# Semaphore ordering in the pipelined windowed-attention projection and in the feed-forward output stage of a raw Bass language-model tower

A Trainium2 kernel in raw Bass, reviewed for correctness before it was run.

## The reference

~~~python
import numpy as np
import jax
import jax.numpy as jnp
def _softmax(x, axis=-1):
    return jax.nn.softmax(x, axis=axis)
def _gelu(x):
    return jax.nn.gelu(x, approximate=True)
def _silu(x):
    return jax.nn.silu(x)
def _sigmoid(x):
    return jax.nn.sigmoid(x)
def _layernorm(x, axis=-1, eps=1e-05):
    m = jnp.mean(x, axis=axis, keepdims=True)
    v = jnp.var(x, axis=axis, keepdims=True)
    return (x - m) / jnp.sqrt(v + eps)
def _scatter_add(tgt, idx, src, axis=0):
    return tgt.at[idx].add(src)
def _segment_sum(src, seg, n):
    return jax.ops.segment_sum(src, seg, n)
kernel_name = 'mk_lm_tower_d2_tok_ids256_r4_8c5da0'
def setup_inputs(seed: int=0):
    np.random.seed(seed)
    _w = jnp.asarray
    def _rec_inputs():
        import jax
        import jax.numpy as jnp
        _rk = jax.random.key(seed)
        x = jax.random.randint(jax.random.fold_in(_rk, 1), (32, 512), 0, 12564, jnp.int32)
        return x
    x = _rec_inputs()
    def _L0_tok_setup():
        import jax, jax.numpy as jnp
        import numpy as np
        VOCAB, N_TURNS, OUT_DIM, POLY_DEG = (50257, 4, 64, 4)
        key = jax.random.key(seed)
        k1, k2, k3 = jax.random.split(key, 3)
        token_ids = jax.random.randint(k1, (16, 1024), 0, VOCAB)
        turns = jax.random.normal(k2, (VOCAB, N_TURNS), dtype=jnp.float32) * 3.0
        poly_coeffs = jax.random.normal(k3, (N_TURNS, POLY_DEG + 1, OUT_DIM), dtype=jnp.float32) * 0.01
        return {'token_ids': token_ids, 'turns': turns, 'poly_coeffs': poly_coeffs}
    _L0_tok_all = _L0_tok_setup()
    _L0_tok_in = {k: v for k, v in _L0_tok_all.items() if k in ('turns', 'poly_coeffs')}
    del _L0_tok_all
    def _L0_attn_setup():
        import jax, jax.numpy as jnp
        import numpy as np
        STD = 0.02
        key = jax.random.key(seed)
        k1, k2, k3 = jax.random.split(key, 3)
        b, n_t, n, n_h = (2, 512, 64, 8)
        r_prime = jax.random.normal(k1, (b, n_t, n), dtype=jnp.float32)
        Q = STD * jax.random.normal(k2, (n_h, n, n), dtype=jnp.float32)
        E = STD * jax.random.normal(k3, (n_h, n, n), dtype=jnp.float32)
        return {'r_prime': r_prime, 'Q': Q, 'E': E}
    _L0_attn_all = _L0_attn_setup()
    _L0_attn_in = {k: v for k, v in _L0_attn_all.items() if k in ('Q', 'E')}
    del _L0_attn_all
    def _L0_ffn_setup():
        import jax, jax.numpy as jnp
        import numpy as np
        E = 8
        K = 2
        D = 64
        H = 128
        DOUT = 64
        EPS = 1e-05
        key = jax.random.key(seed)
        ks = jax.random.split(key, 9)
        s = 0.02
        return {'x': jax.random.normal(ks[0], (4, 2048, D), jnp.float32), 'gamma': 1.0 + 0.05 * jax.random.normal(ks[1], (D,), jnp.float32), 'beta': 0.05 * jax.random.normal(ks[2], (D,), jnp.float32), 'Wr': 0.01 * jax.random.normal(ks[3], (D, E), jnp.float32), 'br': jnp.zeros((E,), jnp.float32), 'W1': s * jax.random.normal(ks[4], (E, D, H), jnp.float32), 'b1': s * jax.random.normal(ks[5], (E, H), jnp.float32), 'W2': s * jax.random.normal(ks[6], (E, H, DOUT), jnp.float32), 'b2': s * jax.random.normal(ks[7], (E, DOUT), jnp.float32)}
    _L0_ffn_all = _L0_ffn_setup()
    _L0_ffn_in = {k: v for k, v in _L0_ffn_all.items() if k in ('gamma', 'beta', 'Wr', 'br', 'W1', 'b1', 'W2', 'b2')}
    del _L0_ffn_all
    def _L1_attn_setup():
        import jax, jax.numpy as jnp
        import numpy as np
        import math
        B, T, D_MODEL = (1, 512, 64)
        N_Q, N_KV = (16, 1)
        D_HEAD = D_MODEL // N_KV
        QPG = N_Q // N_KV
        ROPE_BASE = 10000.0
        WINDOW = 128
        EPS = 1.1920929e-07
        NEG = -1e+30
        def _rope(x, base=ROPE_BASE):
            t, d = (x.shape[-2], x.shape[-1])
            freqs = base ** (-2.0 * jnp.arange(d // 2, dtype=jnp.float32) / d)
            theta = jnp.arange(t, dtype=jnp.float32)[:, None] * freqs[None, :]
            cos, sin = (jnp.cos(theta), jnp.sin(theta))
            x1, x2 = (x[..., 0::2], x[..., 1::2])
            r1 = x1 * cos - x2 * sin
            r2 = x1 * sin + x2 * cos
            return jnp.stack([r1, r2], axis=-1).reshape(x.shape)
        def _rmsnorm(x, w):
            return x * jax.lax.rsqrt(jnp.mean(x * x, axis=-1, keepdims=True) + EPS) * w
        key = jax.random.key(seed)
        k0, k1, k2, k3 = jax.random.split(key, 4)
        x = jax.random.normal(k0, (B, T, D_MODEL), dtype=jnp.float32)
        wq = jax.random.normal(k1, (QPG * N_KV * D_HEAD, D_MODEL), dtype=jnp.float32) * 0.02
        wkv = jax.random.normal(k2, (2 * D_HEAD * N_KV, D_MODEL), dtype=jnp.float32) * 0.02
        wo = jax.random.normal(k3, (D_MODEL, D_HEAD * N_Q * N_KV), dtype=jnp.float32) * 0.02
        q_norm_w = jnp.ones((D_HEAD,), dtype=jnp.float32)
        k_norm_w = jnp.ones((D_HEAD,), dtype=jnp.float32)
        return {'x': x, 'wq': wq, 'wkv': wkv, 'wo': wo, 'q_norm_w': q_norm_w, 'k_norm_w': k_norm_w}
    _L1_attn_all = _L1_attn_setup()
    _L1_attn_in = {k: v for k, v in _L1_attn_all.items() if k in ('wq', 'wkv', 'wo', 'q_norm_w', 'k_norm_w')}
    del _L1_attn_all
    def _L1_ffn_setup():
        import jax, jax.numpy as jnp
        import numpy as np
        B, S, D = (8, 1024, 64)
        H = 4 * D
        CAPACITY = 0.5
        key = jax.random.key(seed)
        ks = jax.random.split(key, 6)
        x = jax.random.normal(ks[0], (B, S, D), dtype=jnp.float32)
        attention_mask = jnp.zeros((B, 1, 1, S), dtype=jnp.float32)
        wr = jax.random.normal(ks[1], (D, 1), dtype=jnp.float32) * 0.02
        br = jnp.zeros((1,), dtype=jnp.float32)
        w1 = jax.random.normal(ks[2], (D, H), dtype=jnp.float32) * 0.02
        b1 = jnp.zeros((H,), dtype=jnp.float32)
        w2 = jax.random.normal(ks[3], (H, D), dtype=jnp.float32) * 0.02
        b2 = jnp.zeros((D,), dtype=jnp.float32)
        return {'x': x, 'attention_mask': attention_mask, 'wr': wr, 'br': br, 'w1': w1, 'b1': b1, 'w2': w2, 'b2': b2}
    _L1_ffn_all = _L1_ffn_setup()
    _L1_ffn_in = {k: v for k, v in _L1_ffn_all.items() if k in ('attention_mask', 'wr', 'br', 'w1', 'b1', 'w2', 'b2')}
    del _L1_ffn_all
    return {'x': x, 'L0_tok_turns': _L0_tok_in['turns'], 'L0_tok_poly_coeffs': _L0_tok_in['poly_coeffs'], 'L0_attn_Q': _L0_attn_in['Q'], 'L0_attn_E': _L0_attn_in['E'], 'L0_ffn_gamma': _L0_ffn_in['gamma'], 'L0_ffn_beta': _L0_ffn_in['beta'], 'L0_ffn_Wr': _L0_ffn_in['Wr'], 'L0_ffn_br': _L0_ffn_in['br'], 'L0_ffn_W1': _L0_ffn_in['W1'], 'L0_ffn_b1': _L0_ffn_in['b1'], 'L0_ffn_W2': _L0_ffn_in['W2'], 'L0_ffn_b2': _L0_ffn_in['b2'], 'L1_attn_wq': _L1_attn_in['wq'], 'L1_attn_wkv': _L1_attn_in['wkv'], 'L1_attn_wo': _L1_attn_in['wo'], 'L1_attn_q_norm_w': _L1_attn_in['q_norm_w'], 'L1_attn_k_norm_w': _L1_attn_in['k_norm_w'], 'L1_ffn_attention_mask': _L1_ffn_in['attention_mask'], 'L1_ffn_wr': _L1_ffn_in['wr'], 'L1_ffn_br': _L1_ffn_in['br'], 'L1_ffn_w1': _L1_ffn_in['w1'], 'L1_ffn_b1': _L1_ffn_in['b1'], 'L1_ffn_w2': _L1_ffn_in['w2'], 'L1_ffn_b2': _L1_ffn_in['b2']}
def reference(x, L0_tok_turns, L0_tok_poly_coeffs, L0_attn_Q, L0_attn_E, L0_ffn_gamma, L0_ffn_beta, L0_ffn_Wr, L0_ffn_br, L0_ffn_W1, L0_ffn_b1, L0_ffn_W2, L0_ffn_b2, L1_attn_wq, L1_attn_wkv, L1_attn_wo, L1_attn_q_norm_w, L1_attn_k_norm_w, L1_ffn_attention_mask, L1_ffn_wr, L1_ffn_br, L1_ffn_w1, L1_ffn_b1, L1_ffn_w2, L1_ffn_b2):
    import jax
    import jax.numpy as jnp
    def _L0_tok_ref(token_ids, turns, poly_coeffs):
        import jax, jax.numpy as jnp
        import numpy as np
        VOCAB, N_TURNS, OUT_DIM, POLY_DEG = (50257, 4, 64, 4)
        base_turns = turns[token_ids]
        x = jax.lax.stop_gradient(jnp.trunc(base_turns)).astype(jnp.float32)
        degs = jnp.arange(POLY_DEG + 1, dtype=jnp.float32)
        xp = x[..., None] ** degs
        emb = jnp.einsum('bstd,tdo->bso', xp, poly_coeffs)
        return emb
    def _L0_attn_ref(r_prime, Q, E):
        import jax, jax.numpy as jnp
        import numpy as np
        STD = 0.02
        Omega = jnp.einsum('bti,hij,buj->bhtu', r_prime, Q, r_prime)
        n_t = r_prime.shape[1]
        mask = jnp.tril(jnp.ones((n_t, n_t), dtype=r_prime.dtype))
        Omega = Omega * mask
        r = jnp.einsum('bhtu,hij,buj->bti', Omega, E, r_prime)
        return r
    def _L0_ffn_ref(x, gamma, beta, Wr, br, W1, b1, W2, b2):
        import jax, jax.numpy as jnp
        import numpy as np
        E = 8
        K = 2
        D = 64
        H = 128
        DOUT = 64
        EPS = 1e-05
        mu = jnp.mean(x, axis=-1, keepdims=True)
        var = jnp.mean(jnp.square(x - mu), axis=-1, keepdims=True)
        xn = (x - mu) * jax.lax.rsqrt(var + EPS) * gamma + beta
        logits = jnp.einsum('bsd,de->bse', xn, Wr) + br
        top_vals, top_idx = jax.lax.top_k(logits, K)
        w = jax.nn.softmax(top_vals, axis=-1)
        w_full = jnp.einsum('bsk,bske->bse', w, jax.nn.one_hot(top_idx, E, dtype=w.dtype))
        y = jnp.zeros(x.shape[:-1] + (DOUT,), x.dtype)
        for e in range(E):
            h = jax.nn.gelu(jnp.einsum('bsd,dh->bsh', xn, W1[e]) + b1[e], approximate=False)
            y_e = jnp.einsum('bsh,hd->bsd', h, W2[e]) + b2[e]
            y = y + y_e * w_full[..., e, None]
        return y
    def _L1_attn_ref(x, wq, wkv, wo, q_norm_w, k_norm_w):
        import jax, jax.numpy as jnp
        import numpy as np
        import math
        B, T, D_MODEL = (1, 512, 64)
        N_Q, N_KV = (16, 1)
        D_HEAD = D_MODEL // N_KV
        QPG = N_Q // N_KV
        ROPE_BASE = 10000.0
        WINDOW = 128
        EPS = 1.1920929e-07
        NEG = -1e+30
        def _rope(x, base=ROPE_BASE):
            t, d = (x.shape[-2], x.shape[-1])
            freqs = base ** (-2.0 * jnp.arange(d // 2, dtype=jnp.float32) / d)
            theta = jnp.arange(t, dtype=jnp.float32)[:, None] * freqs[None, :]
            cos, sin = (jnp.cos(theta), jnp.sin(theta))
            x1, x2 = (x[..., 0::2], x[..., 1::2])
            r1 = x1 * cos - x2 * sin
            r2 = x1 * sin + x2 * cos
            return jnp.stack([r1, r2], axis=-1).reshape(x.shape)
        def _rmsnorm(x, w):
            return x * jax.lax.rsqrt(jnp.mean(x * x, axis=-1, keepdims=True) + EPS) * w
        Bx, Tx, C = x.shape
        q = x @ wq.T
        kv = x @ wkv.T
        k, v = (kv[..., :N_KV * D_HEAD], kv[..., N_KV * D_HEAD:])
        q = q.reshape(Bx, Tx, QPG, N_KV, D_HEAD).transpose(0, 2, 3, 1, 4)
        k = k.reshape(Bx, Tx, 1, N_KV, D_HEAD).transpose(0, 2, 3, 1, 4)
        v = v.reshape(Bx, Tx, 1, N_KV, D_HEAD).transpose(0, 2, 3, 1, 4)
        q = _rmsnorm(_rope(q), q_norm_w)
        k = _rmsnorm(_rope(k), k_norm_w)
        rows = jnp.arange(Tx)[:, None]
        cols = jnp.arange(Tx)[None, :]
        mask = (cols <= rows) & (rows - cols <= WINDOW)
        scale = 1.0 / math.sqrt(D_HEAD)
        scores = jnp.einsum('bqgtd,bqgsd->bqgts', q, k) * scale
        scores = jnp.where(mask[None, None, None], scores, NEG)
        attn = jax.nn.softmax(scores, axis=-1)
        out = jnp.einsum('bqgts,bqgsd->bqgtd', attn, v)
        out = out.transpose(0, 3, 1, 2, 4).reshape(Bx, Tx, QPG * N_KV * D_HEAD)
        return out @ wo.T
    def _L1_ffn_ref(x, attention_mask, wr, br, w1, b1, w2, b2):
        import jax, jax.numpy as jnp
        import numpy as np
        B, S, D = (8, 1024, 64)
        H = 4 * D
        CAPACITY = 0.5
        b, s, d = x.shape
        weights = (jnp.einsum('bsd,do->bso', x, wr) + br)[..., 0]
        k = max(1, int(CAPACITY * s))
        kk = k - 1 if k > 1 else 1
        _, idx = jax.lax.top_k(weights, k)
        sel_idx = idx[:, :kk]
        sel = jnp.take_along_axis(x, sel_idx[:, :, None], axis=1)
        h = jax.nn.gelu(jnp.einsum('bkd,dh->bkh', sel, w1) + b1)
        y = jnp.einsum('bkh,hd->bkd', h, w2) + b2
        w_sel = jnp.take_along_axis(weights, sel_idx, axis=1)
        y = y * w_sel[..., None]
        batch_idx = jnp.arange(b)[:, None]
        processed = jnp.zeros_like(x).at[batch_idx, sel_idx].set(y)
        return processed + x
    h = _L0_tok_ref(x, L0_tok_turns, L0_tok_poly_coeffs)
    h = h + _L0_attn_ref(_layernorm(h, axis=-1), L0_attn_Q, L0_attn_E)
    h = h + _L0_ffn_ref(_layernorm(h, axis=-1), L0_ffn_gamma, L0_ffn_beta, L0_ffn_Wr, L0_ffn_br, L0_ffn_W1, L0_ffn_b1, L0_ffn_W2, L0_ffn_b2)
    h = h + _L1_attn_ref(_layernorm(h, axis=-1), L1_attn_wq, L1_attn_wkv, L1_attn_wo, L1_attn_q_norm_w, L1_attn_k_norm_w)
    h = h + _L1_ffn_ref(_layernorm(h, axis=-1), L1_ffn_attention_mask, L1_ffn_wr, L1_ffn_br, L1_ffn_w1, L1_ffn_b1, L1_ffn_w2, L1_ffn_b2)
    return h
_drawn_inputs = setup_inputs
def setup_inputs(seed=0):
    import zlib
    import numpy as np
    out = dict(_drawn_inputs(seed))
    spreads = {'L0_ffn_br': (0.0, 0.8),
     'L1_attn_q_norm_w': (1.0, 0.6),
     'L1_attn_k_norm_w': (1.0, 0.6),
     'L1_ffn_b1': (0.0, 2.0),
     'L1_ffn_b2': (0.0, 2.0)}
    factors = {'L0_ffn_gamma': 23.514,
     'L0_ffn_beta': 25.689,
     'L0_ffn_Wr': 8.0,
     'L0_ffn_W1': 8.0,
     'L0_ffn_b1': 64.0,
     'L0_ffn_W2': 8.0,
     'L0_ffn_b2': 64.0,
     'L1_attn_wq': 8.0,
     'L1_attn_wkv': 8.0,
     'L1_attn_wo': 8.0,
     'L1_ffn_wr': 8.0,
     'L1_ffn_w1': 54.296,
     'L1_ffn_w2': 41.468}
    for name, (base, spread) in spreads.items():
        noise = np.random.default_rng([zlib.crc32(name.encode()), seed]).standard_normal(out[name].shape)
        drawn = base * np.exp(spread * noise) if base else spread * noise
        out[name] = jnp.asarray(drawn.astype(out[name].dtype))
    for name, factor in factors.items():
        out[name] = (out[name] * factor).astype(out[name].dtype)
    return out
~~~

## The kernel before

This version failed with a data race:

~~~text
PsumBankConflict: PSUM bank conflict (core 0): Activation READ(psum) and the earlier PE WRITE(psum) both use PSUM bank 0, partitions 0-31, and nothing orders them: the earlier instruction is PE instruction #5073 and engine Activation is only synchronized with PE instructions through #5072. Two engines may not access one 2048-byte PSUM bank within the same 32-partition quadrant at the same time, reads included and whether or not their bytes overlap (here partitions 0-127 on PE and 0-127 on Activation): the bank is one single-ported RAM per partition and the hardware does not arbitrate. On trn2 the NEFF runs to completion and NRT reports TRAINIUM_NC_ERROR_TYPE_PSUM_COLLISION (NRT_EXEC_COMPLETED_WITH_ERR, code 1004), a colliding read can return corrupted data and a colliding Activation or DVE write is mostly dropped; measured for every pairing of a PE write, an Activation read or write and a DVE read or write in one block, clean across quadrants and across banks. Order the two with a semaphore wait, or put them on different banks. (neuron-cc's scheduler fences such pairs, in a pass concourse does not run; Tile serializes the accesses to each PSUM bank.)
Prior Instruction I-2436 :  PE Matmult wait:S[s2_xTs]>=1 out=[dt.float32@psum_set:[[4096, 128], [1, 512]]] in=[dt.float32@c_wq1_set:[[1024, 64], [1, 512]], dt.float32@xT_set+128:[[512, 64], [1, 128]]] start_tensor_calc=True stop_tensor_calc=True tile_size=(64, 128) tile_position=(0, 0) 
[cut]
~~~

Parts that the change does not touch are left out, as marked.

~~~python
from contextlib import ExitStack
import numpy as np
import concourse.bass as bass
from concourse import mybir
F32 = mybir.dt.float32
BF16 = mybir.dt.bfloat16
I32 = mybir.dt.int32
U32 = mybir.dt.uint32
ALU = mybir.AluOpType
ACT = mybir.ActivationFunctionType
AX = mybir.AxisListType.X
P = 128
B, S, D = 32, 512, 64
NT = S // P
TURNS, DEG = 4, 5
NF = TURNS * DEG
H0 = 8
HP0 = H0 // 2
NE, HID = 8, 128
NQ = 16
NP = NQ // 2
FF = 256
FC = FF // P
KEEP = 255
EPS = 1e-5
RMS_EPS = 1.1920929e-07
NEG = -1e30
TAKEN = -3.0e38
QK = NQ + 1
VC = D + 1
BANK = 512
# ... lines 32 to 43 left out
LN_STEPS = 4
# ... lines 45 to 69 left out
def embed_attend_experts(nc, w, ids, turns, hid, psum):
    with ExitStack() as ctx:
        def sb(name, shape, dt=F32):
            return ctx.enter_context(nc.sbuf_tensor(name, shape, dt))
        def sem(name):
            return ctx.enter_context(nc.semaphore(name))
# ... lines 76 to 89 left out
        AT = sb("AT", [P, HP0, S])
# ... lines 91 to 159 left out
        GATE_STEPS = 5 + 2 * NT
        TK_STEPS = 9
# ... lines 162 to 506 left out
                start_sum(b - 1)
                for j in range(NT):
                    attend(b, j)
                    add_expert(b - 1, 2 * j)
                    residual(b, j)
                    add_expert(b - 1, 2 * j + 1)
            both(1)
            with dve.Fori(2, B, 1) as b:
                both(b)
            expert_input(B - 1)
            gate(B - 1)
            start_sum(B - 1)
            for e in range(NE):
                add_expert(B - 1, e)
def windowed_attention(nc, w, hid, psum):
    with ExitStack() as ctx:
        def sb(name, shape, dt=F32):
            return ctx.enter_context(nc.sbuf_tensor(name, shape, dt))
        def sem(name):
            return ctx.enter_context(nc.semaphore(name))
        lnc = sb("lnc2", [P, NT, D])
        lnq = sb("lnq2", [P, NT, D])
        lns = sb("lns2", [P, 5, NT])
        x2 = sb("x2", [P, NT, D])
        xT = sb("xT", [D, S])
        sq = sb("sq", [P, QK, D])
        ss = sb("ss", [P, 3, QK])
        ra = sb("ra", [P, QK, D])
        rb = sb("rb", [P, QK, D])
        rc = sb("rc", [P, QK, D])
        qn = sb("qn", [P, QK + 1, D])
        qT = sb("qT", [P, 2, NP, P])
        qTb = sb("qTb", [P, 2, NP, P], BF16)
        kT = sb("kT", [P, S])
        kTb = sb("kTb", [P, S], BF16)
        vv = sb("vv", [P, NT, VC])
        mb = sb("mb", [P, 2, NQ], BF16)
        prob = sb("prob", [P, 2, 2, 2, P])
        rcp = sb("rcp", [P, 2, 2])
        o = sb("o", [P, NQ, D])
        oT = sb("oT", [P, NP, P])
        s_ln = sem("s2_ln")
        s_var = sem("s2_var")
        s_vt = sem("s2_vt")
        s_rstd = sem("s2_rstd")
        s_x = sem("s2_x")
        s_xT = sem("s2_xT")
        s_xTs = sem("s2_xTs")
        s_qkv = sem("s2_qkv")
        s_sq = sem("s2_sq")
        s_ssum = sem("s2_ssum")
        s_sst = sem("s2_sst")
        s_rms = sem("s2_rms")
        s_rab = sem("s2_rab")
        s_rot = sem("s2_rot")
        s_qn = sem("s2_qn")
        s_qkT = sem("s2_qkT")
        s_qTs = sem("s2_qTs")
        s_qTb = sem("s2_qTb")
        s_S1 = sem("s2_S1")
        s_m = sem("s2_m")
        s_ST = sem("s2_ST")
        s_e = sem("s2_e")
        s_p = sem("s2_p")
        s_pv = sem("s2_pv")
        s_rcp = sem("s2_rcp")
        s_o = sem("s2_o")
        s_oT = sem("s2_oT")
        s_oTs = sem("s2_oTs")
        s_y = sem("s2_y")
        s_h = sem("s2_h")
        proj = psum[:, 0:3 * BANK]
        qk_ps = proj[:, 0:QK * D].rearrange("p (h d) -> p h d", d=D)
        v_ps = proj[:, QK * D:(QK + 1) * D]
        kT_ps = proj[:, 1152:1152 + P]
        y_ps = proj[:, 1280:1280 + D]
        def blocks(j):
            return 2 if j > 0 else 1
        def pair(bank):
            return psum[:, bank * BANK:(bank + 2) * BANK].rearrange("p (h c) -> p h c", h=2)
        def probs(j, i):
            return prob[:, i % 2, :, :, :]
        def tiles(eng, step, final):
            def batch(b, last):
                for j in range(NT):
                    if j + 1 < NT:
                        step(b, j, b, j + 1)
                    elif not last:
                        step(b, j, b + 1, 0)
                    else:
                        final(b, j)
            batch(0, False)
            with eng.Fori(1, B - 1, 1) as b:
                batch(b, False)
            batch(B - 1, True)
        passed_pool, passed_pe, passed_dve = (sem(f"s2_passed_{e}") for e in ("pool", "pe", "dve"))
        block = ctx.enter_context(nc.Block())
        @block.gpsimd
        def _(pool):
            def norm(b):
                rstd_pool(pool, b, lns[:, 3, :], lns[:, 2, :], lns[:, 4, :], w["mhalf"][:, 0:NT], D, EPS,
                          s_var, s_vt, s_rstd, passed_pool)
            def rotate(b, j):
                n = NT * b + j
                rstd_pool(pool, n, ss[:, 2, :], ss[:, 0, :], ss[:, 1, :], w["mhalf"][:, :], D, RMS_EPS,
                          s_ssum, s_sst, s_rms, passed_pool)
                pool.wait_ge(s_rab, n + 1)
                pool.tensor_tensor(rc[:, :, :], ra[:, :, :], rb[:, :, :], ALU.add).then_inc(s_rot, 1)
            def round_qk(b, j):
                n = NT * b + j
                pool.wait_ge(s_qTs, n + 1)
                wait(pool, s_m, NP * (n - 1))
                apart(pool, passed_pool)
                pool.tensor_copy(kTb[:, j * P:(j + 1) * P], kT[:, j * P:(j + 1) * P])
                pool.tensor_copy(qTb[:, j % 2, :, :], qT[:, j % 2, :, :]).then_inc(s_qTb, 1)
            def window(b, j, i):
                n = NP * (NT * b + j) + i
                pool.wait_ge(s_e, n + 1)
                apart(pool, passed_pool)
                p = probs(j, i)
                last = pool.affine_select(out=p[:, :, 0, :], in_=p[:, :, 0, :], compare_op=ALU.is_ge, fill=0.0, base=0,
                                          pattern=[[0, 2], [1, P]], channel_multiplier=-1)
                if blocks(j) == 2:
                    last = pool.affine_select(out=p[:, :, 1, :], in_=p[:, :, 1, :], compare_op=ALU.is_ge, fill=0.0,
                                              base=0, pattern=[[0, 2], [-1, P]], channel_multiplier=1)
                last.then_inc(s_p, 1)
            def step(b, j, nb, nj):
                if nj == 0:
                    norm(nb)
                for i in range(3):
                    window(b, j, i)
                rotate(nb, nj)
                for i in range(3, NP):
                    window(b, j, i)
                round_qk(nb, nj)
            norm(0)
            rotate(0, 0)
            round_qk(0, 0)
            tiles(pool, step, lambda b, j: [window(b, j, i) for i in range(NP)])
        @block.tensor
        def _(pe):
            def mm(out, lhsT, rhs, start=True, stop=True):
                return pe.matmul(out, lhsT, rhs, start=start, stop=stop, skip_group_check=True)
            def transpose_x(b):
                pe.wait_ge(s_x, b + 1)
                wait(pe, s_oTs, 2 * NT * b - 2)
                apart(pe, passed_pe)
                for j in range(NT):
                    last = pe.transpose(proj[0:D, j * P:(j + 1) * P], x2[:, j, :], w["ident"][:, :])
                last.then_inc(s_xT, 1)
            def project(b, j):
                n = NT * b + j
                pe.wait_ge(s_xTs, b + 1)
                wait(pe, s_oTs, 2 * n - 2)
                wait(pe, s_h, n - 1)
                t = xT[:, j * P:(j + 1) * P]
                mm(proj[:, 0:BANK], t, w["wq1"][:, 0:BANK])
                mm(proj[:, BANK:2 * BANK], t, w["wq1"][:, BANK:2 * BANK])
                mm(proj[:, 2 * BANK:2 * BANK + 2 * D], t, w["wkv"][:, :]).then_inc(s_qkv, 1)
            def transpose_qk(b, j):
                n = NT * b + j
                pe.wait_ge(s_qn, n + 1)
                for i in range(NP):
                    pe.transpose(proj[:, i * P:(i + 1) * P], flat(qn[:, 2 * i:2 * i + 2, :]), w["ident"][:, :])
                pe.transpose(kT_ps, flat(qn[:, NQ:NQ + 2, :]), w["ident"][:, :]).then_inc(s_qkT, 1)
            def scores(b, j, i):
                n = NP * (NT * b + j) + i
                if i == 0:
                    pe.wait_ge(s_qTb, NT * b + j + 1)
                wait(pe, s_m, n)
                keys = P * blocks(j)
                first = P * (2 - blocks(j))
                for hh in range(2):
                    dst = pair(3)[:, hh, 0:keys]
                    c = slice(hh * D, hh * D + D)
                    mm(dst, w["identb"][:, :], w["wmask"][:, first:2 * P], True, False)
                    last = mm(dst, qTb[c, j % 2, i, :], kTb[c, (j + 1) * P - keys:(j + 1) * P], False, True)
                last.then_inc(s_S1, 1)
            def shifted(b, j, i):
                n = NP * (NT * b + j) + i
                pe.wait_ge(s_m, n + 1)
                wait(pe, s_e, n)
                for hh in range(2):
                    c = slice(hh * D, hh * D + D)
                    shift = mb[:, j % 2, 2 * i + hh:2 * i + hh + 1].broadcast_to([P, P])
                    for k in range(blocks(j)):
                        dst = pair(5)[:, hh, k * P:(k + 1) * P]
                        mm(dst, kT[c, (j - k) * P:(j - k + 1) * P], qT[c, j % 2, i, :], True, False)
                        last = mm(dst, shift, w["nidentb"][:, :], False, True)
                last.then_inc(s_ST, 1)
            def weigh(b, j, i):
                n = NP * (NT * b + j) + i
                pe.wait_ge(s_p, n + 1)
                wait(pe, s_o, n)
                for hh in range(2):
                    lo = 7 * BANK + hh * VC
                    for k in range(blocks(j)):
                        last = mm(psum[:, lo:lo + VC], probs(j, i)[:, hh, k, :], vv[:, j - k, :], k == 0,
                                  k == blocks(j) - 1)
                last.then_inc(s_pv, 1)
            def heads(b, j, mid):
                scores(b, j, 0)
                for i in range(NP):
                    if i + 1 < NP:
                        scores(b, j, i + 1)
                    shifted(b, j, i)
                    if i >= 1:
                        weigh(b, j, i - 1)
                    if i == 5 and mid is not None:
                        mid()
                weigh(b, j, NP - 1)
            def output(b, j):
                n = NT * b + j
                pe.wait_ge(s_o, NP * (n + 1))
                for c in range(2):
                    for i in range(NP // 2):
                        h = 2 * (c * NP // 2 + i)
                        last = pe.transpose(proj[:, c * BANK + i * P:c * BANK + (i + 1) * P],
                                            flat(o[:, h:h + 2, :]), w["ident"][:, :])
                    last.then_inc(s_oT, 1)
                for c in range(2):
                    pe.wait_ge(s_oTs, 2 * n + c + 1)
                    for i in range(c * NP // 2, (c + 1) * NP // 2):
                        last = mm(y_ps, oT[:, i, :], w["wo1"][:, i, :], i == 0, i == NP - 1)
                last.then_inc(s_y, 1)
            def step(b, j, nb, nj):
                n = NT * b + j
                if nj == 0:
                    transpose_x(nb)
                project(nb, nj)
                def mid():
                    transpose_qk(nb, nj)
                heads(b, j, mid)
                pe.wait_ge(s_qTs, n + 2)
                output(b, j)
            def final(b, j):
                heads(b, j, None)
                output(b, j)
            transpose_x(0)
            project(0, 0)
            transpose_qk(0, 0)
            tiles(pe, step, final)
        @block.scalar
        def _(act):
            def copy_xT(b):
                act.wait_ge(s_xT, b + 1)
                act.copy(xT[:, :], proj[0:D, 0:S]).then_inc(s_xTs, 1)
            def squares(b, j):
                n = NT * b + j
                act.wait_ge(s_qkv, n + 1)
                wait(act, s_ssum, n)
                wait(act, s_pv, NP * (n - 2))
                act.activation(sq[:, :, :], qk_ps, ACT.Square)
                act.copy(vv[:, j, 0:D], v_ps).then_inc(s_sq, 1)
            def copy_qk(b, j):
                n = NT * b + j
                act.wait_ge(s_qkT, n + 1)
                act.activation(flat(qT[:, j % 2, :, :]), proj[:, 0:NP * P], ACT.Copy, scale=w["qscale"][:, 0:1])
                act.activation(kT[:, j * P:(j + 1) * P], kT_ps, ACT.Copy, scale=w["knw"][:, 0:1]).then_inc(s_qTs, 1)
            def exps(b, j, i):
                n = NP * (NT * b + j) + i
                act.wait_ge(s_ST, n + 1)
                wait(act, s_pv, n - 1)
                n_k = blocks(j)
                act.activation(probs(j, i)[:, :, 0:n_k, :],
                               pair(5)[:, :, 0:n_k * P].rearrange("p h (k t) -> p h k t", t=P),
                               ACT.Exp).then_inc(s_e, 1)
            def output(b, j):
                n = NT * b + j
                for c in range(2):
                    act.wait_ge(s_oT, 2 * n + c + 1)
                    if c == 0:
                        wait(act, s_y, n)
                    act.copy(flat(oT[:, c * NP // 2:(c + 1) * NP // 2, :]),
                             proj[:, c * BANK:(c + 1) * BANK]).then_inc(s_oTs, 1)
            def step(b, j, nb, nj):
                if nj == 0:
                    copy_xT(nb)
                squares(nb, nj)
                for i in range(NP):
                    exps(b, j, i)
                    if i == 6:
                        copy_qk(nb, nj)
                output(b, j)
            def final(b, j):
                for i in range(NP):
                    exps(b, j, i)
                output(b, j)
            copy_xT(0)
            squares(0, 0)
            copy_qk(0, 0)
            tiles(act, step, final)
        @block.vector
        def _(dve):
            def norm(b):
                wait(dve, s_xT, b)
                layernorm_dve(dve, b, row(hid, b), lnc[:, :, :], lnq[:, :, :], lns, [x2[:, :, :]],
                              s_ln, s_var, s_rstd, s_x)
            def rotate(b, j):
                n = NT * b + j
                dve.wait_ge(s_sq, n + 1)
                wait(dve, s_rot, n)
                even = qk_ps[:, :, 0::2]
                odd = qk_ps[:, :, 1::2]
                dve.tensor_tensor(ra[:, :, :], qk_ps, w["cos_t"][:, j, :].unsqueeze(1).broadcast_to([P, QK, D]),
                                  ALU.mult)
                dve.tensor_tensor(rb[:, :, 0::2], odd, w["nsin_t"][:, j, :].unsqueeze(1).broadcast_to([P, QK, D // 2]),
                                  ALU.mult)
                dve.tensor_tensor(rb[:, :, 1::2], even, w["sin_t"][:, j, :].unsqueeze(1).broadcast_to([P, QK, D // 2]),
                                  ALU.mult).then_inc(s_rab, 1)
                dve.tensor_reduce(ss[:, 0, :], sq[:, :, :], AX, ALU.add).then_inc(s_ssum, 1)
# ... lines 818 to 843 left out
            def residual(b, j):
                dve.wait_ge(s_y, NT * b + j + 1)
                dst = row(hid, b)[:, j, :]
                dve.tensor_tensor(dst, dst, y_ps, ALU.add).then_inc(s_h, 1)
            def heads(b, j, early, mid):
                maximum(b, j, 0)
                maximum(b, j, 1)
                if early is not None:
                    early()
                for i in range(2, NP):
                    maximum(b, j, i)
                    divide(b, j, i - 2)
                    if i == 4 and mid is not None:
                        mid()
                divide(b, j, NP - 2)
                divide(b, j, NP - 1)
            def step(b, j, nb, nj):
                if nj == 0:
                    norm(nb)
                def early():
                    rotate(nb, nj)
                def mid():
                    normalise(nb, nj)
                heads(b, j, early, mid)
                residual(b, j)
            def final(b, j):
                heads(b, j, None, None)
                residual(b, j)
            dve.memset(vv[:, :, D:VC], 1.0)
            norm(0)
            rotate(0, 0)
            normalise(0, 0)
            tiles(dve, step, final)
def feed_forward(nc, w, hid, zw, wall, w_dram, psum):
    with ExitStack() as ctx:
        def sb(name, shape, dt=F32):
            return ctx.enter_context(nc.sbuf_tensor(name, shape, dt))
        def sem(name):
            return ctx.enter_context(nc.semaphore(name))
        def bank(n, lo, hi, parts=P):
            return psum[0:parts, n * BANK + lo:n * BANK + hi]
        lnc = sb("lnc3", [P, NT, D])
        lnq = sb("lnq3", [P, NT, D])
        lns = sb("lns3", [P, 5, NT])
        x3 = sb("x3", [P, NT, D])
        xT = sb("xT3", [D, S])
        gf = sb("gf", [P, FC, S])
        wcol = sb("wcol", [P, NT])
        yb = sb("yb", [P, NT, D])
        wrow = sb("wrow", [1, S])
        s_ln = sem("s3_ln")
        s_var = sem("s3_var")
        s_vt = sem("s3_vt")
        s_rstd = sem("s3_rstd")
        s_x = sem("s3_x")
        s_base = sem("s3_base")
        s_xT = sem("s3_xT")
        s_xTs = sem("s3_xTs")
        s_w = sem("s3_w")
        s_wrow = sem("s3_wrow")
        s_wall = sem("s3_wall")
        s_wback = sem("s3_wback")
        s_wcol = sem("s3_wcol")
        s_h = sem("s3_h")
        s_g = sem("s3_g")
        s_y = sem("s3_y")
        s_yb = sem("s3_yb")
        s_zw = sem("s3_zw")
        passed_pool, passed_pe, passed_dve = (sem(f"s3_passed_{e}") for e in ("pool", "pe", "dve"))
        block = ctx.enter_context(nc.Block())
        @block.sync
        def _(sp):
            def store(b):
                sp.wait_ge(s_wrow, b + 1)
                sp.dma_start(w_dram[bass.ds(b, 1), :], wrow[:, :]).then_inc(s_wall, 16)
            batches(sp, store)
            sp.wait_ge(s_wall, 16 * B)
            sp.dma_start(wall[:, :], w_dram[:, :]).then_inc(s_wback, 16)
            sp.wait_ge(s_wback, 16)
        @block.gpsimd
        def _(pool):
            batches(pool, lambda b: rstd_pool(pool, b, lns[:, 3, :], lns[:, 2, :], lns[:, 4, :],
                                              w["mhalf"][:, 0:NT], D, EPS, s_var, s_vt, s_rstd, passed_pool))
        @block.tensor
        def _(pe):
            def transpose_x(b):
                pe.wait_ge(s_x, b + 1)
                wait(pe, s_xTs, b)
                apart(pe, passed_pe)
                for j in range(NT):
                    last = pe.transpose(bank(0, j * P, j * P + P, D), x3[:, j, :], w["ident"][:, :])
                last.then_inc(s_xT, 1)
            def feed(b):
                pe.wait_ge(s_xTs, b + 1)
                wait(pe, s_wcol, b)
                wait(pe, s_wrow, b)
                for j in range(NT):
                    pe.matmul(bank(6, j, j + 1), xT[:, j * P:(j + 1) * P], w["wrf"][:, :], start=True, stop=True)
                pe.matmul(bank(7, 0, S, 1), w["wrf"][:, :], xT[:, :], start=True, stop=True).then_inc(s_w, 1)
                for c in range(FC):
                    wait(pe, s_g, FC * b)
                    pe.matmul(bank(1 + c, 0, S), w["w1f"][:, c * P:(c + 1) * P], xT[:, :], start=True,
                              stop=True).then_inc(s_h, 1)
            def out(b):
                pe.wait_ge(s_g, FC * b + FC)
                wait(pe, s_yb, b)
                for j in range(NT):
                    for c in range(FC):
                        last = pe.matmul(bank(5, j * D, j * D + D), gf[:, c, j * P:(j + 1) * P], w["w2f"][:, c, :],
                                         start=c == 0, stop=c == FC - 1)
                last.then_inc(s_y, 1)
            transpose_x(0)
            def both(b):
                feed(b - 1)
                transpose_x(b)
                out(b - 1)
            both(1)
            with pe.Fori(2, B, 1) as b:
                both(b)
            feed(B - 1)
            out(B - 1)
        @block.scalar
        def _(act):
            def copy_xT(b):
                act.wait_ge(s_xT, b + 1)
                wait(act, s_h, FC * b)
                act.copy(xT[:, :], bank(0, 0, S, D)).then_inc(s_xTs, 1)
            def feed(b):
                act.wait_ge(s_w, b + 1)
                wait(act, s_wall, 16 * b)
                act.activation(wrow[:, :], bank(7, 0, S, 1), ACT.Identity,
                               bias=w["brf"][0:1, 0:1]).then_inc(s_wrow, 1)
                for c in range(FC):
                    act.wait_ge(s_h, FC * b + c + 1)
                    wait(act, s_y, b)
                    act.activation(gf[:, c, :], bank(1 + c, 0, S), ACT.Gelu_apprx_tanh,
                                   bias=w["b1f"][:, c:c + 1]).then_inc(s_g, 1)
            copy_xT(0)
            def both(b):
                feed(b - 1)
                copy_xT(b)
            both(1)
            with act.Fori(2, B, 1) as b:
                both(b)
            feed(B - 1)
        @block.vector
        def _(dve):
            def norm(b):
                wait(dve, s_xT, b)
                layernorm_dve(dve, b, row(hid, b), lnc[:, :, :], lnq[:, :, :], lns, [x3[:, :, :]],
                              s_ln, s_var, s_rstd, s_x)
                dve.wait_ge(s_x, b + 1)
                dve.tensor_tensor(row(hid, b), row(hid, b), x3[:, :, :], ALU.add).then_inc(s_base, 1)
            def out(b):
                dve.wait_ge(s_w, b + 1)
                dve.tensor_scalar(wcol[:, :], bank(6, 0, NT), w["brf"][:, 0:1], None, ALU.add).then_inc(s_wcol, 1)
                dve.wait_ge(s_y, b + 1)
                dve.tensor_tensor(yb[:, :, :], bank(5, 0, NT * D).rearrange("p (a d) -> p a d", d=D),
                                  w["b2f"][:, :].unsqueeze(1).broadcast_to([P, NT, D]), ALU.add).then_inc(s_yb, 1)
                dve.wait_ge(s_yb, b + 1)
                dve.tensor_tensor(row(zw, b), yb[:, :, :], each(wcol[:, :], D), ALU.mult).then_inc(s_zw, 1)
            norm(0)
            def both(b):
                norm(b)
                out(b - 1)
            both(1)
            with dve.Fori(2, B, 1) as b:
                both(b)
            out(B - 1)
def select_and_store(nc, w, hid, zw, wall, psum, out):
    OG = 4
    ROUNDS = (KEEP + 1) // 8
    with ExitStack() as ctx:
        def sb(name, shape, dt=F32):
            return ctx.enter_context(nc.sbuf_tensor(name, shape, dt))
        def sem(name):
            return ctx.enter_context(nc.semaphore(name))
        work = sb("work", [B, S])
        t8 = sb("t8", [B, 8])
        i8 = sb("i8", [B, 8], U32)
        i8f = sb("i8f", [B, 8])
        drop = sb("drop", [B, S])
        sel = sb("sel", [B, S])
        selT = sb("selT", [P, NT, B])
        add = sb("add", [P, 2, OG, NT, D])
        s_top = sem("s4_top")
        s_rep = sem("s4_rep")
        s_idx = sem("s4_idx")
        s_sel = sem("s4_sel")
        s_selT = sem("s4_selT")
        s_selTs = sem("s4_selTs")
        s_add = sem("s4_add")
        s_out = sem("s4_out")
        s_done = sem("s4_done")
        out_v = out.rearrange("b (j p) d -> p b j d", p=P)
        passed_pool, passed_pe, passed_dve = (sem(f"s4_passed_{e}") for e in ("pool", "pe", "dve"))
        block = ctx.enter_context(nc.Block())
        @block.vector
        def _(dve):
            dve.max(t8[:, :], wall[:, :]).then_inc(s_top, 1)
            dve.wait_ge(s_top, 1)
            dve.match_replace(work[:, :], t8[:, :], wall[:, :], TAKEN).then_inc(s_rep, 1)
            with dve.Fori(1, ROUNDS - 1, 1) as r:
                dve.wait_ge(s_rep, r)
                apart(dve, passed_dve)
                dve.max(t8[:, :], work[:, :]).then_inc(s_top, 1)
                dve.wait_ge(s_top, r + 1)
                apart(dve, passed_dve)
                dve.match_replace(work[:, :], t8[:, :], work[:, :], TAKEN).then_inc(s_rep, 1)
            dve.wait_ge(s_rep, ROUNDS - 1)
            dve.max(t8[:, :], work[:, :]).then_inc(s_top, 1)
            dve.wait_ge(s_top, ROUNDS)
            dve.max_index(i8[:, :], t8[:, :], work[:, :]).then_inc(s_idx, 1)
            dve.match_replace(work[:, :], t8[:, :], work[:, :], TAKEN).then_inc(s_rep, 1)
            dve.wait_ge(s_idx, 1)
            dve.tensor_copy(i8f[:, :], i8[:, :]).then_inc(s_idx, 1)
            dve.wait_ge(s_idx, 2)
            dve.tensor_scalar(drop[:, :], w["iota_row"][:, :], i8f[:, 7:8], None, ALU.is_equal).then_inc(s_idx, 1)
            dve.wait_ge(s_idx, 3)
            dve.wait_ge(s_rep, ROUNDS)
            dve.scalar_tensor_tensor(sel[:, :], work[:, :], TAKEN, drop[:, :], ALU.is_equal,
                                     ALU.subtract).then_inc(s_sel, 1)
            dve.wait_ge(s_selT, 1)
            dve.tensor_copy(selT[:, :, :].rearrange("p a b -> p (a b)"), psum[:, 0:NT * B]).then_inc(s_selTs, 1)
            dve.wait_ge(s_selTs, 1)
            for q in range(B // OG):
                rows = slice(q * OG, (q + 1) * OG)
                if q >= 2:
                    dve.wait_ge(s_out, q - 1)
                m = selT[:, :, rows].rearrange("p a b -> p b a").unsqueeze(3).broadcast_to([P, OG, NT, D])
                dve.tensor_tensor(add[:, q % 2, :, :, :], zw[:, rows, :, :], m, ALU.mult).then_inc(s_add, 1)
                dve.wait_ge(s_add, q + 1)
                dve.tensor_tensor(hid[:, rows, :, :], hid[:, rows, :, :], add[:, q % 2, :, :, :],
                                  ALU.add).then_inc(s_out, 1)
        @block.tensor
        def _(pe):
            pe.wait_ge(s_sel, 1)
            for j in range(NT):
                last = pe.transpose(psum[:, j * B:(j + 1) * B], sel[:, j * P:(j + 1) * P], w["ident"][0:B, 0:B])
            last.then_inc(s_selT, 1)
        @block.sync
        def _(sp):
            for q in range(B // OG):
                sp.wait_ge(s_out, q + 1)
                sp.dma_start(out_v[:, q * OG:(q + 1) * OG, :, :].rearrange("p b j d -> p (b j) d"),
                             hid[:, q * OG:(q + 1) * OG, :, :].rearrange("p b j d -> p (b j) d")).then_inc(s_done, 16)
            sp.wait_ge(s_done, 16 * (B // OG))
SHAPES = {
    "ident": (P, [P]), "causal": (P, [P]), "wmask_f": (P, [2 * P]), "cos_t": (P, [NT, D]), "sin_t": (P, [NT, D // 2]),
    "nsin_t": (P, [NT, D // 2]), "iota8": (P, [NE]), "iota_row": (B, [S]), "mhalf": (P, [QK]),
    "coef": (NF, [D]), "qw0": (D, [H0 * D]), "ew0": (D, [H0 * D]), "gam": (D, [1]), "bet": (D, [1]),
    "wr0": (D, [NE]), "br0": (P, [NE]), "w1e": (D, [NE, HID]), "b1e": (P, [NE]), "w2e": (P, [NE, D]),
    "b2p": (NT * NE, [NT, D]), "wq1": (D, [NQ * D]), "wkv": (D, [2 * D]), "wo1": (P, [NP, D]), "qnw": (P, [1]),
    "knw": (P, [1]), "wrf": (D, [1]), "brf": (P, [1]), "w1f": (D, [FF]), "b1f": (P, [FC]), "w2f": (P, [FC, D]),
    "b2f": (P, [D]),
}
def tower(nc, a, ids, turns, out):
    with ExitStack() as ctx:
        def sb(name, shape, dt=F32):
            return ctx.enter_context(nc.sbuf_tensor(name, shape, dt))
        def sem(name):
            return ctx.enter_context(nc.semaphore(name))
        w = {}
        for name, (parts, free) in SHAPES.items():
            w[name] = sb("c_" + name, [parts] + free)
        w["identb"] = sb("identb", [P, P], BF16)
        w["nidentb"] = sb("nidentb", [P, P], BF16)
        w["wmask"] = sb("wmask", [P, 2 * P], BF16)
        w["qscale"] = sb("qscale", [P, 1])
        hid = sb("hid", [P, B, NT, D])
        zw = sb("zw", [P, B, NT, D])
        wall = sb("wall", [B, S])
        w_dram = nc.dram_tensor("router_weights", (B, S), F32).ap()
        psum = ctx.enter_context(nc.psum_tensor("psum", [P, 8 * BANK], F32))
        s_load = sem("s_load")
        with nc.Block() as block:
            @block.sync
            def _(sp):
                for name in SHAPES:
                    parts, free = SHAPES[name]
                    dst = w[name]
                    dst = dst[:, :] if len(free) == 1 else dst[:, :, :]
                    sp.dma_start(dst, a[name]).then_inc(s_load, 16)
            @block.vector
            def _(dve):
                dve.wait_ge(s_load, 16 * len(SHAPES))
                dve.tensor_copy(w["identb"][:, :], w["ident"][:, :])
                dve.tensor_scalar(w["nidentb"][:, :], w["ident"][:, :], -1.0, None, ALU.mult)
                dve.tensor_copy(w["wmask"][:, :], w["wmask_f"][:, :])
                dve.tensor_scalar(w["qscale"][:, :], w["qnw"][:, :], float(D) ** -0.5, None, ALU.mult)
        embed_attend_experts(nc, w, ids, turns, hid, psum)
        windowed_attention(nc, w, hid, psum)
        feed_forward(nc, w, hid, zw, wall, w_dram, psum)
        select_and_store(nc, w, hid, zw, wall, psum, out)
def layouts(x):
    f = {k: np.asarray(v) for k, v in x.items()}
    t = np.arange(S, dtype=np.float32)[:, None]
    freq = np.float32(10000.0) ** (-2.0 * np.arange(D // 2, dtype=np.float32) / D)
    theta = (t * freq[None, :].astype(np.float32)).astype(np.float32)
    cos = np.cos(theta).astype(np.float32).reshape(NT, P, D // 2).transpose(1, 0, 2)
    sin = np.sin(theta).astype(np.float32).reshape(NT, P, D // 2).transpose(1, 0, 2)
    q, k = np.arange(P)[:, None], np.arange(2 * P)[None, :] - P
    b2p = np.zeros((NT, NE, NT, D), np.float32)
    for j in range(NT):
        b2p[j, :, j, :] = f["L0_ffn_b2"]
    arrays = {
        "ident": np.eye(P, dtype=np.float32),
        "causal": np.triu(np.ones((P, P), np.float32)),
        "wmask_f": np.where((k <= q) & (q - k <= P), 0.0, NEG).astype(np.float32),
        "cos_t": np.repeat(cos, 2, axis=2), "sin_t": sin, "nsin_t": -sin,
        "iota8": np.tile(np.arange(NE, dtype=np.float32), (P, 1)),
        "iota_row": np.tile(np.arange(S, dtype=np.float32), (B, 1)),
# ... lines 1156 to 1160 left out
        "wr0": f["L0_ffn_Wr"], "br0": np.tile(f["L0_ffn_br"], (P, 1)),
# ... lines 1162 to 1165 left out
        "qnw": np.tile(f["L1_attn_q_norm_w"], 2).reshape(P, 1),
        "knw": np.tile(f["L1_attn_k_norm_w"], 2).reshape(P, 1),
        "wrf": f["L1_ffn_wr"], "brf": np.tile(f["L1_ffn_br"], (P, 1)),
        "w1f": f["L1_ffn_w1"], "b1f": f["L1_ffn_b1"].reshape(FC, P).T,
        "w2f": f["L1_ffn_w2"].reshape(FC, P, D).transpose(1, 0, 2), "b2f": np.tile(f["L1_ffn_b2"], (P, 1)),
# ... lines 1171 to 1174 left out
def kernel(**inputs):
# ... lines 1176 to 1180 left out
    for name, v in arrays.items():
        feeds["in_" + name] = v
        a[name] = nc.dram_tensor("in_" + name, v.shape, F32, kind="ExternalInput").ap()
    feeds["in_ids"], feeds["in_turns"] = ids, turns
    ids_d = nc.dram_tensor("in_ids", ids.shape, mybir.dt.from_np(ids.dtype), kind="ExternalInput").ap()
    turns_d = nc.dram_tensor("in_turns", turns.shape, F32, kind="ExternalInput").ap()
    out = nc.dram_tensor("out", (B, S, D), F32, kind="ExternalOutput").ap()
# ... lines 1188 to 1191 left out
~~~

## The change

The attention stage projects the next tile's q, k and v while the current tile's heads run, and the projection, the q/k transposes and the output transposes share PSUM banks 0 to 2. The change makes `project` wait until the scalar engine has copied the previous tile's transposed q and k out of those banks. In the feed-forward stage, the vector engine now waits for the previous batch's weighted product before it rewrites `wcol` and `yb`.

~~~diff
--- before.py
+++ after.py
@@ -658,8 +658,9 @@
                 n = NT * b + j
                 pe.wait_ge(s_xTs, b + 1)
                 wait(pe, s_oTs, 2 * n - 2)
                 wait(pe, s_h, n - 1)
+                wait(pe, s_qTs, n)
                 t = xT[:, j * P:(j + 1) * P]
                 mm(proj[:, 0:BANK], t, w["wq1"][:, 0:BANK])
                 mm(proj[:, BANK:2 * BANK], t, w["wq1"][:, BANK:2 * BANK])
                 mm(proj[:, 2 * BANK:2 * BANK + 2 * D], t, w["wkv"][:, :]).then_inc(s_qkv, 1)
@@ -995,8 +996,9 @@
                 dve.wait_ge(s_x, b + 1)
                 dve.tensor_tensor(row(hid, b), row(hid, b), x3[:, :, :], ALU.add).then_inc(s_base, 1)
             def out(b):
                 dve.wait_ge(s_w, b + 1)
+                wait(dve, s_zw, b)
                 dve.tensor_scalar(wcol[:, :], bank(6, 0, NT), w["brf"][:, 0:1], None, ALU.add).then_inc(s_wcol, 1)
                 dve.wait_ge(s_y, b + 1)
                 dve.tensor_tensor(yb[:, :, :], bank(5, 0, NT * D).rearrange("p (a d) -> p a d", d=D),
                                   w["b2f"][:, :].unsqueeze(1).broadcast_to([P, NT, D]), ALU.add).then_inc(s_yb, 1)
~~~

## The check

The check is the build for the chip, then a run in the instruction-level simulator with its race detector on. The run must end, and the outputs must be finite and agree with the reference within bounds. The ways it can end:

A. it passes
B. a data race: two accesses to the same memory (SBUF, PSUM or DRAM) that nothing orders, a PSUM bank conflict among them
C. a semaphore race: a wait that different increments can meet, or an increment or clear that is not ordered with a wait and can change what the wait sees
D. deadlock or hang: instructions wait on each other for ever, whether the build finds the cycle, the simulator stops, or the run times out
E. NaN or inf turns up in an output or on the way
F. wrong values: finite, but they differ from the reference by more than the check allows
G. a read of memory that was never written or still holds another tile's data, or an access out of bounds
H. the build refuses the kernel: no space, an operand or instruction that the hardware rules do not allow, or a check of the builder such as low-precision accumulation
I. the chip stops the program with an error

## The review, before the run

**The reported conflict.** The PE order at the start is `transpose_x(0)`, `project(0,0)`, `transpose_qk(0,0)`, `project(0,1)`. The reported matmul reads `xT_set+128`, so it is `project(0,1)`. It overwrites bank 0 while `copy_qk(0,0)` reads it. With n=1, `wait(pe, s_qTs, n)` requires one completed `copy_qk`. The increment sits on the second activation, which reads `kT_ps`, so all three banks are covered. For n≥2, `pe.wait_ge(s_qTs, n + 2)` in the preceding step already gave the same bound. ACT reaches `copy_qk(0,0)` without needing `project(0,1)`, so there is no cycle.

**Other traffic on banks 0–2.**
- `transpose_x(b)` waits for `s_oTs` 2·NT·b−2, which covers output tile NT·b−2. The earlier `s_qTs` wait covers `copy_qk(NT*b-1)`.
- `project(n)` follows `output(n-2)`. `s_oTs` 2n−2 and `s_h` n−1 cover the readers of the output transposes and of `y_ps`.
- ACT `squares` and DVE `rotate` both read `qk_ps`, but `rotate` waits for `s_sq` n+1.
- `transpose_qk` waits for `s_qn`, which lies downstream of both.
- `output(n)` writes bank 2 only after `s_qTs` n+2. The c=0 and c=1 copies read separate banks.

**Banks 3–7.**
- Scores wait for `s_m` g before reusing banks 3 and 4.
- `shifted` waits for `s_e` g before reusing banks 5 and 6.
- `weigh` waits for `s_o` g before reusing bank 7.
- Groups sharing a bank run one after another. A later start clears written-bits, not data (the Trainium skill, "PSUM — Partial Sum Buffer"), so the k=0 block survives.

**SBUF reuse in attention.**
- `prob` has two slots, and `exps(g)` waits for `s_pv` g−1, so `weigh(g-2)` is done.
- `vv[j]` at tile n was last read no later than by tile n−3. `s_pv` NP·(n−2) covers that.
- `qTb` parity is covered by `s_m` NP·(n−1).
- `qT`, `kT`, `o`, `xT` and `mb` are ordered through PE program order.

**Progress.** PE's `mid` runs at i=5 and needs `normalise`, which DVE runs at i=4. That needs pool `rotate`, which follows window 2. `copy_qk` follows exp 6, and `shifted(6)` comes after `mid`. No cycle appears, including the steps where `nj == 0`.

**Feed-forward.** In the loop, `norm` lies between consecutive `out` calls. The last `out(B-1)` directly follows `out(B-2)`, so the new `wait(dve, s_zw, b)` matters there. After `out(b-1)` the count is exactly b, so it cannot block.
- Banks 0, 1/2, 5, 6 and 7 are guarded by `s_xTs`, `s_g`, `s_yb`, `s_wcol` and `s_wrow`.
- `copy_xT(b)` waits for `s_h` FC·b.
- `wrow` reuse waits for `s_wall` 16·b, so only one store is in flight. The readback waits for 16·B.

**Selection.** The loop runs r=1..30. `s_rep` reaches 31 = ROUNDS−1, then 32. `s_top` reaches 32. Dropping the 256th index leaves KEEP=255, which matches `kk`.

**Numerics.** The bf16 maximum only shifts the softmax, and the exponent argument is recomputed in fp32. Masked keys can exceed the row maximum before `affine_select`. RMS-normalised q and k keep the difference far below overflow. Router near-ties could flip a token, but the change does not touch them.

**Least trusted.** `dve.max_index(i8[:, :], t8[:, :], work[:, :])` is followed by an in-place `match_replace` on `work` with no wait between. It is a read followed by a write on one in-order engine. The Trainium skill, "VectorE: DVE Perf Modes", warns about read-after-write on one engine, and this is the opposite order. A stricter detector would object. The bodies of `normalise`, `maximum` and `divide` are not shown. The failing run stopped at the first attention tile, so it says nothing about later attention trips or the two following stages.

Chances: A 0.63, B 0.18, C 0.03, D 0.04, E 0.02, F 0.06, G 0.01, H 0.02, I 0.01.

Forecast: A

## The result

The version passed the check.

## Why

**The reported conflict.** The message places the PE write at instruction #5073. It is a matmul that reads `xT_set+128` and waits on `s2_xTs` for 1, which makes it the first matmul of `project(0, 1)`. Activation is synchronized with PE only through #5072. In PE code order, `transpose_qk(0, 0)` ends just before `project(0, 1)`, with the `kT_ps` transpose that carries `then_inc(s_qkT, 1)`. The reader released by that increment is `copy_qk(0, 0)`, whose first activation reads `proj[:, 0:NP * P]`, banks 0 and 1.

At n=1 the old waits held nothing back: `wait(pe, s_oTs, 2 * n - 2)` and `wait(pe, s_h, n - 1)` both ask for 0, and `s_xTs` was already 1. The added `wait(pe, s_qTs, n)` asks for 1. That increment is on the second activation of `copy_qk`, which also empties `kT_ps` in bank 2. The failing and passing versions differ there only by this wait, and the conflict is gone.

**Later trips.** The step for tile n ends with `pe.wait_ge(s_qTs, n + 2)` and `output`. The next step projects tile n+2, where the new wait asks for the same n+2. The line therefore acts only for tile 1, which is projected before any `output`.

**The index.** With n−1, tile 1 would wait for 0 and the old conflict would return (not run). With n+1, the waiter is PE in `project(0, 0)`. The increment it wants comes from `copy_qk(0, 0)`, which waits for `transpose_qk(0, 0)`. That call stands after `project(0, 0)` in PE order, so nothing would move (not run).

**Rest of banks 0 to 2.** `transpose_x` waits `s_oTs` to 2·NT·b−2, so the copies of tile NT·b−2, the last output before it, are done. `project(n)` waits `s_h` to n−1, so `y_ps` of tile n−2 has been added. `rotate` waits `s_sq` to n+1, which keeps the vector reads of `qk_ps` behind the scalar ones. Within `step`, `output` starts after `copy_qk` of the next tile, so bank 2 is free for `y_ps`; in `final` there is no next tile.

**Other reuse.** The earlier contents of `vv[:, j]` are read no later than by tile n−3, and `wait(act, s_pv, NP * (n - 2))` counts exactly through that tile. `prob` has two slots, and `wait(act, s_pv, n - 1)` leaves only the previous pair in flight.

**Feed-forward.** After `out(b-1)` the count of `s_zw` is b, so `wait(dve, s_zw, b)` asks only for increments from earlier in the same stream and cannot hang. Its likeliest use is at `out(B-1)`, which follows `out(B-2)` with no `norm` between them. It holds the rewrite of `wcol` and `yb` until the earlier multiply has read them.

**Selection.** `s_rep` goes 1, then 31 after thirty loop trips, then 32. `s_top` ends at 32. The ranks taken number 256, and `drop` removes the last, leaving 255.

**Not settled.** The failing run stopped before feed-forward, and no run shown keeps the first edit without the second. Whether the `s_zw` wait was needed is therefore open. The passing run accepted `max_index` reading `work` and the in-place `match_replace` then writing it on the same engine with no wait. The bodies of `normalise`, `maximum` and `divide` are not printed. For those, the pass is the only evidence.

## On a chip

The pass leaves open whether the chip's `Exp` results stay close enough that no near-tie in the 255-token selection flips, and whether its `Gelu_apprx_tanh` results, which the router weights behind that selection do not use, keep the output within bounds. That `work` may be overwritten directly after `max_index` on the same engine rests on the code and this pass, and nothing shown measures it on a chip.

## The review in hindsight

The forecast was right. The deciding step was to read `xT_set+128` as tile 1, evaluate the new wait at n=1, and then see that "For n≥2, `pe.wait_ge(s_qTs, n + 2)` in the preceding step already gave the same bound." That showed the one uncovered trip and that the new wait closes it. Checking that `copy_qk(0,0)` does not need `project(0,1)` ruled out a hang at that wait.

The Activation reader was named without an argument. The #5072 and #5073 numbers in the message, set against PE code order, pin it to `copy_qk(0, 0)`.

There is one inconsistency. The review says the new `s_zw` wait "matters there" for `out(B-1)`, yet accepts a read followed by a write on one engine with no wait when it discusses `max_index` and `match_replace`. These are the same kind of ordering. No run shows that the `s_zw` wait was required.

## What to carry to other kernels

In a software-pipelined kernel, evaluate every wait with its real number in the prologue and the first steady trip. An ordering that the loop body supplies one step earlier may be missing for the first tile projected ahead.
When a PSUM bank serves several stages in turn, list every reader of the bank on every engine, and check that the next writer is ordered after each of them, by a wait of its own or a chain of waits, not only after the readers of its own stage.
Before adding such a wait, check that the awaited increment does not depend on anything later in the waiter's own stream.
